# A change to a kernel

A Trainium2 kernel in raw Bass. Each change is traced through the code before it is run; then its result is given, and at the end why.

## The inputs

From the reference program:

~~~python
kernel_name = 'mk_gnn_preln_d4_gnn_r64_228c9c'
~~~

The reference program's inputs, by name, type and shape:

~~~text
x: float32 [100000, 64]
src: int32 [25000]
dst: int32 [25000]
edge_attr_64: float32 [25000, 64]
L0_gnn_memory_weights: float32 [64]
L0_gnn_gru_w_ih: float32 [192, 64]
L0_gnn_gru_w_hh: float32 [192, 64]
L0_gnn_gru_b_ih: float32 [192]
L0_gnn_gru_b_hh: float32 [192]
L0_gnn_wt_w: float32 [4096, 64]
L0_gnn_wt_b: float32 [4096]
L0_gnn_gcn_bias: float32 [64]
L1_gnn_W1: float32 [64, 128]
L1_gnn_b1: float32 [128]
L1_gnn_W2: float32 [128, 64]
L1_gnn_b2: float32 [64]
L2_gnn_W_self: float32 [64, 64]
L2_gnn_W_neigh: float32 [64, 64]
L2_gnn_bias: float32 [64]
L3_gnn_W_att: float32 [4, 64, 64]
L3_gnn_a_src: float32 [4, 64]
L3_gnn_a_dst: float32 [4, 64]
L3_gnn_W_g: float32 [64, 64]
L3_gnn_b_g: float32 [64]
L3_gnn_W_w: float32 [128, 64]
L3_gnn_b_w: float32 [64]
~~~

## The kernel

This version passes the check below. Parts that the changes do not touch are left out, as marked.

~~~python
import numpy as np
import concourse.bass as bass
from concourse import mybir
F32 = mybir.dt.float32
I32 = mybir.dt.int32
ALU = mybir.AluOpType
ACT = mybir.ActivationFunctionType
AX = mybir.AxisListType
N, E, D = 100000, 25000, 64
P = 125
T = E // P
G = 5
GC = T // G
UC = 8
GU = GC // UC
HALF = GC // 2
# ... lines 17 to 19 left out
DU = DC // UC
HC, HU = DC // 2, DU // 2
LONE = 5
DENSE_STAGES = (1,)
RK = 4
HEADS = 4
# ... lines 26 to 30 left out
_NORM, _MOMENTS = 8, 7
def _turn(dense=False, **edge):
    chunk = {"dl": 32, "ds0": 32, "ds1": 32, "df": 1, "dr": 2, "std": 3, "o": 2 * DU,
             "dve": 2 * _NORM + _MOMENTS + 2} if dense else {}
    return {k: edge.get(k, 0) + chunk.get(k, 0) for k in {**edge, **chunk}}
TURN = {
    "rows": _turn(True, gx=16 * HALF, hc=1, std=1, o=GU, dve=_NORM),
# ... lines 38 to 44 stand in the diff
BY_BUFFER = {"xl0": 32, "xl1": 32}
DST_TURN = [
    _turn(True, gd=16 * HALF, xu=1, o=GU, dve=_NORM + 3, std=1),
    {**BY_BUFFER, "xu": 1, "o": GU},
    {**BY_BUFFER, "zl": 32, "xu": 1, "o": GU},
    {"dve": 1, "xu": 1},
    {**BY_BUFFER, "xu": 1, "o": GU, "dve": 1},
]
class Seen:
    def __init__(self):
        self.n, self.g, self.per, self.start = {name: 1 for name in COUNT_FROM_ONE}, None, {}, {}
    def add(self, name, k=1):
        self.n[name] = self.n.get(name, 0) + k
        return self.value(name)
# ... lines 59 to 61 left out
    def by_pairs(self, engine, per, body):
        with engine.Fori(0, G // 2) as k:
            self.enter(k, {name: v if name in ("xl0", "xl1") else 2 * v for name, v in per.items()})
            body(k * 2, 0)
            body(k * 2 + 1, 1)
            self.leave(G // 2)
# ... lines 68 to 70 left out
    def leave(self, turns):
        got = {k: v - self.start.get(k, 0) for k, v in self.n.items() if v != self.start.get(k, 0)}
        assert got == {k: v for k, v in self.per.items() if v}, (got, self.per)
        for k, v in got.items():
            self.n[k] += v * (turns - 1)
        self.g, self.per = None, {}
COUNT_FROM_ONE = ("o", "zu", "am", "hc", "df", "dr", "xu", "ds1")
def gnn_kernel(nc, a, out):
# ... lines 79 to 89 left out
    zt = nc.dram_tensor("zt", (E, D), F32, kind="Internal").ap()
    xt_v = xt.rearrange("(p t) d -> p t d", p=P)
    zt_v = zt.rearrange("(p t) d -> p t d", p=P)
# ... lines 93 to 99 left out
    Xs = sb("Xs", [P, T, D])
    Y = sb("Y", [128, T, D])
    tmpA = sb("tmpA", [P, GC, D])
    tmpB = sb("tmpB", [P, GC, D])
    xdg = sb("xdg", [P, GC, D])
# ... lines 105 to 110 left out
    HT = sb("HT", [128, 2, 512])
    YT = sb("YT", [128, 2, 512])
# ... lines 113 to 126 left out
    S = sb("S", [P, T, HEADS])
# ... lines 128 to 163 left out
    gru = tmpB[0:64, 0:4, :]
    gsm = sb("gsm", [64, 12])
    wtb = din[0:64, 0:2, :]
    BROW_L0, BROW_DENSE, BROW_L1, BROW_L2, BROW_END = range(5)
    W_L0, W_SELF, W_NEIGH, W_ATT, W_HOP = 0, 1, 2, 3, 7
# ... lines 169 to 176 left out
    ones_b = sb("ones_b", [3, P], BF16)
    parts_b = sb("parts_b", [3, 5, D], BF16)
    part = sb("part", [1, 3, 5 * D], BF16)
    rest = sb("rest", [1, 5 * D])
    bcol = sb("bcol", [P, 12])
    mcol = sb("mcol", [P, 16])
    psT = [nc.alloc_psum_tensor(f"psT{i}", [128, 512], F32) for i in range(2)]
    psM = [nc.alloc_psum_tensor(f"psM{i}", [128, 512], F32) for i in range(2)]
# ... lines 185 to 190 stand in the diff
    s_rl = sem("rank_dst_loaded")
    s_ru = sem("rank_dst_used")
    s_rc = sem("rank_chain")
    s_bad = sem("disorder_counted")
    s_nb = sem("disorder_summed")
    s_turns = sem("turns_ready")
# ... lines 197 to 226 left out
    s_xu = sem("dst_rows_updated")
    s_zs = sem("self_parts_stored")
# ... lines 229 to 232 left out
    s_h = sem("h_ready")
# ... lines 234 to 239 left out
    s_ou = sem("unit_used")
# ... lines 241 to 255 left out
    PARTS = [(0, 120), (120, P)]
# ... lines 257 to 299 left out
    def cols(t, g, lo=0, n=GC):
        return t[0:P, bass.ds(g * GC + lo, n)] if len(t.shape) == 2 else t[0:P, bass.ds(g * GC + lo, n), :]
# ... lines 302 to 306 left out
    def unit_rows(ps):
        return ps[0:P, :].rearrange("p (c d) -> p c d", d=D)
    with nc.Block() as block:
        @block.sync
        def _(sp):
            see = Seen()
            def await_(semaphore, count):
                sp.wait_ge(semaphore, count)
                sp.nop(nofuse=True)
            def await_both(semaphores, count):
                for semaphore in semaphores:
                    await_(semaphore, count)
            def dense_load(c):
                for lo, hi in PARTS:
                    sp.dma_start(din[lo:hi, :, :], x_v[lo:hi, bass.ts(c, DC), :]).then_inc(s_dl, 16)
            def dense_store(c):
                for z in range(2):
                    await_(s_dr, see.add("dr"))
                    for lo, hi in PARTS:
                        sp.dma_start(out_v[lo:hi, bass.ds(c * DC + HC * z, HC), :], dout[lo:hi, HC * z:HC * z + HC, :]).then_inc(s_ds[z], 16)
            def dense_stored(chunks):
                for z in range(2):
                    await_(s_ds[z], 32 * (chunks + 1) if z == 0 else 32 * chunks + 1)
            def x_load(g, b):
                for lo, hi in PARTS:
                    sp.dma_start(xd[b][lo:hi, :, :], xt_v[lo:hi, bass.ts(g, GC), :]).then_inc(s_xl[b], 16)
            def x_store(g, b, buffers=xd):
                for lo, hi in PARTS:
                    sp.dma_start(xt_v[lo:hi, bass.ts(g, GC), :], buffers[b][lo:hi, :, :]).then_inc(s_xs, 16)
                await_(s_xs, see.add("xs", 32))
            sp.wait_ge(s_preset, 3)
            for lo, hi in PARTS:
                sp.dma_start(dst_i[lo:hi, :], dst_in[lo:hi, :]).then_inc(s_raw, 16)
                sp.dma_start(src_i[lo:hi, :], src_in[lo:hi, :]).then_inc(s_raw, 16)
            sp.dma_start(next_i[0:P - 1, :], dst_in[1:P, 0:1], allow_slow_non_contiguous=True).then_inc(s_raw, 16)
            for dst, src in loads:
                sp.dma_start(dst, src, allow_slow_non_contiguous=True).then_inc(s_in, 16)
            for lo, hi in PARTS:
                sp.dma_start(node_tab.rearrange("(p n) c -> p (n c)", p=P)[lo:hi, :],
                             tmpA[lo:hi, 0:25, :].rearrange("p a b -> p (a b)")).then_inc(s_ds[0], 16)
            sp.wait_ge(s_raw, 80)
            for lo, hi in PARTS:
                sp.dma_start(src_v[lo:hi, :], src_i[lo:hi, :]).then_inc(s_rawc, 16)
                sp.dma_start(dst_v[lo:hi, :], dst_i[lo:hi, :]).then_inc(s_rawc, 16)
            sp.wait_ge(s_turns, 1)
            rank_turns = sp.value_load(turns_i[0:1, 0:1], min_val=1, max_val=E // RK)
            with sp.Fori(0, rank_turns) as k:
                await_(s_ru, k + 1)
                sp.dma_start(near_i[:, :], a["dst"].rearrange("(a m) -> a m", a=1)[:, bass.ts(k, RK)].to_broadcast([P, RK])).then_inc(s_rl, 16)
            sp.wait_ge(s_rank, 1)
            for lo, hi in PARTS:
                sp.dma_start(rank_v[lo:hi, :], rank_i[lo:hi, :]).then_inc(s_rs, 16)
            sp.wait_ge(s_perm, 1)
            for lo, hi in PARTS:
                sp.dma_start(src_i[lo:hi, :], src_v[lo:hi, :]).then_inc(s_edges, 16)
                sp.dma_start(dst_i[lo:hi, :], dst_v[lo:hi, :]).then_inc(s_edges, 16)
# ... lines 363 to 365 left out
            for k in range(3):
                sp.dma_start(parts_b[k:k + 1, :, :].rearrange("p a b -> p (a b)"), part[:, k, :]).then_inc(s_parts, 16)
            sp.wait_ge(s_set, 1)
            dense_load(0)
            def chunk(c, last=False):
                await_(s_df, see.add("df"))
                if not last:
                    dense_load(c + 1)
                dense_store(c)
            for phase, turns in (("rows", G), ("lone", LONE), ("table", G)):
                with sp.Fori(0, turns) as g:
                    see.enter(g, {"df": 1, "dr": 2})
                    chunk(g + FIRST_CHUNK[phase])
                    see.leave(turns)
            for stage in range(STAGES):
                if stage == 1:
                    sp.wait_ge(s_st, 1)
                    sp.wait_ge(s_perm, 2)
# ... lines 384 to 409 stand in the diff
                def dst_rows(g, b):
                    last = isinstance(g, int) and g == G - 1
                    if stage > 0 and not last:
                        x_load(g + 1, 1 - b)
                    await_(s_xu, see.add("xu"))
                    if stage == 2 and not last:
# ... lines 416 to 418 left out
                    else:
                        await_both(s_out, see.add("out", 16 * HALF))
                if stage == 3:
                    for g in range(G):
                        sp.wait_ge(s_xu, see.add("xu"))
                        for lo, hi in PARTS:
                            sp.dma_start(gt_v[lo:hi, g * GC:(g + 1) * GC, :], Y[lo:hi, g * GC:(g + 1) * GC, :]).then_inc(s_g1, 16)
                    continue
                if stage == 0:
                    def first_rows(g, b):
                        await_(s_df, see.add("df"))
                        dense_load(g + FIRST_CHUNK["dst"] + 1)
                        await_(s_xu, see.add("xu"))
                        x_store(g, b, xd0)
                        dense_store(g + FIRST_CHUNK["dst"])
                    see.by_pairs(sp, {"xu": 1, "xs": 32, "df": 1, "dr": 2}, first_rows)
# ... lines 435 to 444 left out
        def _(pool):
# ... lines 446 to 448 left out
            nc.gpsimd.memset(tmpA[:, :, :], 0.0).then_inc(s_preset, 1)
            nc.gpsimd.memset(ones[:, :], 1.0).then_inc(s_preset, 1)
            nc.gpsimd.memset(BV[:, :, :], 0.0).then_inc(s_preset, 1)
            nc.gpsimd.memset(ones_b[:, :], 1.0).then_inc(s_preset, 1)
            nc.gpsimd.iota(rep_i[:, :], pattern=[[1, T]], base=-NOREP, channel_multiplier=T).then_inc(s_preset, 1)
            nc.gpsimd.memset(epsc[:, :], EPS).then_inc(s_preset, 1)
            for k, semaphore in enumerate((s_o, s_ou, s_zu, s_am, s_hc, s_df, s_dr, s_xu, s_ru, s_ds[1])):
# ... lines 456 to 458 left out
            nc.gpsimd.affine_select(out=ident[:, :], in_=ident[:, :], compare_op=ALU.not_equal, fill=1.0,
                                    base=0, pattern=[[-1, 128]], channel_multiplier=1).then_inc(s_preset, 1)
            def cut_carry_matrices():
                pool.wait_ge(s_kraw, 3)
                nc.gpsimd.affine_select(out=Kc[:, :], in_=Kc[:, :], compare_op=ALU.is_ge, fill=0.0,
                                        base=-1, pattern=[[1, P]], channel_multiplier=-1).then_inc(s_kcut, 1)
                for m in (Bm, KP):
                    nc.gpsimd.affine_select(out=m[:, :], in_=m[:, :], compare_op=ALU.is_ge, fill=0.0,
                                            base=-1, pattern=[[-1, P]], channel_multiplier=1).then_inc(s_kcut, 1)
# ... lines 468 to 473 left out
            def group(g, before, semaphores, issue):
                for z in range(2):
                    if before > 0:
                        pool.wait_ge(semaphores[z], 16 * HALF * before)
                    for t in range(g * GC + z * HALF, g * GC + (z + 1) * HALF):
                        issue(t, semaphores[z])
            def await_(semaphore, count):
                pool.wait_ge(semaphore, count)
                pool.nop(nofuse=True)
# ... lines 483 to 486 left out
            with pool.Fori(0, move_turns) as t:
                for dst, src in ((move_rank, rank_v), (move_src, src_in), (move_dst, dst_in)):
                    nc.gpsimd.dma_start(dst[:, :], src[:, bass.ts(t, 1)], allow_slow_non_contiguous=True).then_inc(s_ml, 16)
                await_(s_ml, t * 48 + 48)
                scatter(src_s, E, move_rank, 0, move_src[:, :], s_mo)
                scatter(dst_s, E, move_rank, 0, move_dst[:, :], s_mo)
                await_(s_mo, t * 32 + 32)
            nc.gpsimd.memset(bcol[:, 11:12], 0.0).then_inc(s_perm, 1)
            def permute_attr():
                pool.wait_ge(s_eac, 16)
                with pool.Fori(0, move_turns) as t:
                    nc.gpsimd.dma_start(move_rank[:, :], rank_v[:, bass.ts(t, 1)], allow_slow_non_contiguous=True).then_inc(s_al, 16)
                    nc.gpsimd.dma_start(move_ea[:, :], ea_in[:, bass.ts(t, 1), :].rearrange("p a d -> p (a d)")).then_inc(s_al, 16)
                    await_(s_al, t * 32 + 32)
                    scatter(ea_s, E, move_rank, 0, move_ea[:, :], s_ao)
                    await_(s_ao, t * 16 + 16)
# ... lines 503 to 539 left out
            for g in range(G):
                pool.wait_ge(s_xu, 6 * G + g + 2)
                group(g, g, s_out, lambda t, s: scatter(out, N, sct_i, t, xd[g % 2][:, t - g * GC, :], s))
            for z in range(2):
                pool.wait_ge(s_out[z], 16 * HALF * G)
        @block.tensor
        def _(pe):
# ... lines 547 to 551 left out
            nc.tensor.matmul(psS[0:P, 0:1], ones[0:P, 0:P], bad[:, 0:1], start=True, stop=True).then_inc(s_nb, 1)
            pe.wait_ge(s_in, NLOAD)
            pe.wait_ge(s_preset, 10)
            done(nc.tensor.transpose(psO[0][:, 0:64], wtb.rearrange("p a b -> p (a b)"), ident[0:64, 0:64]))
# ... lines 556 to 559 left out
            done(nc.tensor.matmul(psS[:, 0:64], ones[0:64, :], diag[0:64, 0, 0:64], start=True, stop=True))
            done(nc.tensor.matmul(psO[1][0:1, 0:64], b1c[:, 1:2], W2[:, :], start=True, stop=True))
            done(nc.tensor.matmul(psO[1][0:1, 64:128], bgc[:, :], wwt[:, 1, :], start=True, stop=True))
            pe.wait_ge(s_act, 4)
            for h in range(HEADS):
                done(nc.tensor.matmul(psM[0][:, 64 * h:64 * h + 64], HT[0:64, 0, 128 * h:128 * h + 128],
                                      wwt[:, 0, :], start=True, stop=True))
            done(nc.tensor.matmul(psM[0][:, 256:320], HT[0:64, 1, 0:128], wwt[:, 1, :], start=True, stop=True))
            pe.wait_ge(s_c1, 1)
            done(nc.tensor.matmul(psO[1][0:P, 128:192], ones[0:1, 0:P], carry[0:1, :], start=True, stop=True))
            pe.wait_ge(s_ids, 2)
            done(nc.tensor.matmul(psS[0:P, 64:64 + P], ones[0:P, 0:P], diag[:, 1, :], start=True, stop=True))
            done(nc.tensor.matmul(psS[0:P, 192:192 + P], ones[0:P, 0:P], diag[:, 2, :], start=True, stop=True))
            pe.wait_ge(s_cnt, 1)
            pe.wait_ge(s_kcut, 3)
            done(nc.tensor.matmul(psS[0:P, 320:321], Kc[:, :], invdeg[:, T - 1:T], start=True, stop=True))
            done(nc.tensor.transpose(psS[0:1, 384:384 + P], c8[:, 0:1], ident[0:P, 0:P]))
            def transposes(src, col, bank):
# ... lines 578 to 602 stand in the diff
                pe.wait_ge(s_h, see.add("h"))
                for k in range(n + 1):
                    if k < n:
                        transposes(src, UC * k, k % 2)
                    if k >= 1:
                        u = k - 1
                        free_result(u)
                        pe.wait_ge(s_ht, see.add("ht"))
                        for q in range(UC // 2):
# ... lines 612 to 628 stand in the diff
                        transposes(src, col + UC * k, k % 2)
                    if 1 <= k <= n:
                        u = k - 1
                        pe.wait_ge(s_ht, see.add("ht"))
# ... lines 633 to 639 stand in the diff
                for u in range(n):
                    if u + 1 < n:
                        transposes(src, UC * (u + 1), (u + 1) % 2)
                    pe.wait_ge(s_ht, see.add("ht"))
                    for z in range(2):
                        half = slice(64 * z, 64 * z + 64)
# ... lines 646 to 652 stand in the diff
                            last = nc.tensor.matmul(psO[u % 2][0:P, 128 * q + 64 * z:128 * q + 64 * z + 64],
                                                    YT[:, z, q * P:(q + 1) * P], W2[:, :], start=False,
                                                    stop=(q == UC // 2 - 1 and z == 1))
                    last.then_inc(s_o, 1)
            def messages(n):
                for u in range(n):
                    src = tmpA if u % 2 == 0 else tmpB
                    pe.wait_ge(s_h, see.add("h"))
                    for k in range(HEADS + 1):
                        if k < HEADS:
                            transposes(src, UC * k, k % 2)
                        if k >= 1:
# ... lines 665 to 668 left out
                            for q in range(UC // 2):
                                last = nc.tensor.matmul(psZ[0:P, 128 * q:128 * q + 128], HT[:, h % 2, q * P:(q + 1) * P],
                                                        BW[:, W_ATT + h, :], start=(h == 0 and q == 0),
                                                       stop=(h == HEADS - 1 and q == UC // 2 - 1))
                            last.then_inc(s_am, 1)
            def carries(kinds, stage):
                for kind in kinds:
                    pe.wait_ge(s_ct, see.add("ct"))
                    if kind == "sum":
                        last = nc.tensor.matmul(psS[0:P, 0:D], Kc[:, :], Y[0:P, T - 1, :], start=True, stop=True)
                    elif kind == "messages":
                        last = nc.tensor.matmul(psS[0:P, 0:D], Kc[:, :], Xs[:, T - 1, :], start=True, stop=True)
                    elif kind == "den":
                        last = nc.tensor.matmul(psS[0:P, 0:HEADS], Kc[:, :], Sd[:, T - 1, :], start=True, stop=True)
                    elif kind == "hold":
                        last = nc.tensor.matmul(psS[0:P, 0:HEADS], Bm[:, :], Sd[:, 0, :], start=True, stop=True)
                    else:
                        last = nc.tensor.matmul(psS[0:P, 0:HEADS * P], ones[0:P, 0:P], diag[:, :, :], start=True, stop=True)
                    last.then_inc(s_cp, 1)
# ... lines 688 to 690 left out
            def dense_relu():
                for half in range(2):
                    relu_units(dh, HC * half, HU, BROW_END)
# ... lines 694 to 697 left out
            with pe.Fori(0, G) as g:
                see.enter(g, turn(CHUNK, h=1, ht=GU, o=GU))
                dense_lin()
                lin(tmpA, 0, GU, W_L0, BROW_L0)
                dense_relu()
                see.leave(G)
            for turns in (LONE, G):
                with pe.Fori(0, turns) as g:
# ... lines 706 to 708 left out
                    see.leave(turns)
            for stage in range(STAGES):
                if stage > 0:
                    per = {1: {}, 2: {"h": 2, "ht": 2 * GU, "o": 2 * GU, "y": GU}, 3: {"h": 2, "ht": 2 * GU, "o": 2 * GU},
                           4: {"h": GU, "ht": HEADS * GU, "zu": GU}}[stage]
                    with pe.Fori(0, G) as g:
                        see.enter(g, turn(CHUNK if stage in DENSE_STAGES else {}, **per))
                        if stage in DENSE_STAGES:
# ... lines 717 to 724 stand in the diff
                        elif stage == 4:
                            messages(GU)
                        see.leave(G)
                carries(CARRY[stage], stage)
                if stage == 1:
                    see.by_pairs(pe, {"h": 1, "ht": GU, "y": 2 * GU, "o": GU}, lambda g, b: mlp_units((tmpA, tmpB)[b], GU))
                elif stage != 3:
                    with pe.Fori(0, G) as g:
                        see.enter(g, turn(CHUNK if stage == 0 else {}, h=1, ht=GU, o=GU))
                        if stage == 0:
                            dense_lin()
                            lin(tmpA, 0, GU, W_L0, BROW_L0)
                            dense_relu()
                        elif stage == 2:
                            lin(tmpB, 0, GU, W_NEIGH, None)
                        else:
                            lin(tmpA, 0, GU, W_HOP, BROW_END)
                        see.leave(G)
# ... lines 743 to 745 left out
        def _(act):
# ... lines 747 to 753 left out
            nc.scalar.activation(HT[0:64, 0, :], psT[0][0:64, :], ACT.Copy).then_inc(s_act, 1)
            nc.scalar.activation(HT[0:64, 1, 0:128], psT[1][0:64, 0:128], ACT.Copy).then_inc(s_act, 1)
            act.wait_ge(s_gate, 3)
            nc.scalar.activation(dinvd[:, :], dinvd[:, :], ACT.Sqrt).then_inc(s_act, 1)
            act.wait_ge(s_pe, 14)
            def evac(bank):
                act.wait_ge(s_tr, see.add("tr"))
                nc.scalar.activation(HT[:, bank, 0:4 * P], psT[bank][:, 0:4 * P], ACT.Copy).then_inc(s_ht, 1)
# ... lines 762 to 776 stand in the diff
                    if k >= 1:
                        relu(k - 1)
            def mlp_units(n):
                for k in range(n + 1):
                    if k < n:
                        free_transposed(k)
                        evac(k % 2)
                    if k >= 1:
                        o = see.value("o") - (2 if k < n else 1)
                        act.wait_ge(s_o, o)
                        for z in range(2):
                            act.wait_ge(s_m, see.add("m"))
                            nc.scalar.activation(YT[:, z, 0:4 * P], psM[z][:, 0:4 * P], ACT.Relu, bias=b1c[:, 0:1]).then_inc(s_y, 1)
# ... lines 790 to 797 left out
            def roots(n, k=sm):
                act.wait_ge(s_var, see.add("var"))
                nc.scalar.activation(k[:, 5, 0:n], k[:, 2, 0:n], ACT.Sqrt, bias=epsc[:, 0:1], scale=1.0 / D).then_inc(s_std, 1)
            def copy_h(dst, src):
                nc.scalar.activation(dst, src, ACT.Copy).then_inc(s_hc, 1)
# ... lines 803 to 820 left out
            with act.Fori(0, G) as g:
                see.enter(g, turn(CHUNK, h=1, tr=GU, o=GU, var=1))
                dense_lin()
                roots(GC)
                act.wait_ge(s_h, see.value("h") - 1)
                see.add("h")
                copy_h(cols(Y, g), tmpA[:, :, :])
                roots(HC)
                lin(GU)
                roots(HC)
                dense_relu(False)
                see.leave(G)
            with act.Fori(0, LONE) as g:
                see.enter(g, CHUNK)
                dense()
                see.leave(LONE)
            with act.Fori(0, G) as g:
                see.enter(g, turn(CHUNK, gt=16 * HALF))
                dense()
                both(act, s_gt, see.add("gt", 16 * HALF))
                nc.scalar.activation(cols(dinvs, g), Tg[:, bass.ts(g, GC), 1], ACT.Sqrt, bias=ones[0:P, 0:1]).then_inc(s_std, 1)
                see.leave(G)
            for stage in range(STAGES):
                if stage > 0:
                    per = {1: {"var": 1}, 2: {"var": 2, "h": 2, "tr": 2 * GU, "o": 2 * GU, "m": GU},
                           3: {"var": 2, "h": 2, "tr": 2 * GU, "o": 2 * GU}, 4: {"h": GU, "tr": HEADS * GU, "am": HEADS * GU}}[stage]
# ... lines 847 to 853 stand in the diff
                            roots(GC)
                            lin(GU)
                        if stage in (2, 3):
# ... lines 857 to 872 stand in the diff
                        see.leave(G - end)
                    if end:
                        src_work(G - 1, last=True)
                if stage != 3:
                    with act.Fori(0, G) as g:
                        see.enter(g, turn(CHUNK if stage == 0 else {}, h=1, tr=GU, o=GU, **({"m": 2 * GU} if stage == 1 else {"var": 1} if stage == 0 else {})))
                        see.add("h")
                        if stage == 0:
                            dense_lin()
                            roots(GC)
                            roots(HC)
                            lin(GU)
                            roots(HC)
                            dense_relu(False)
                        elif stage == 1:
                            mlp_units(GU)
                        else:
                            lin(GU)
                        see.leave(G)
# ... lines 892 to 895 left out
        def _(dve):
            see = Seen()
            v = nc.vector
            def chain(ins):
                ins.then_inc(s_dve, 1)
                see.add("dve")
# ... lines 902 to 995 left out
            v.tensor_tensor(carry[0:1, :], psO[1][0:1, 0:64], bwr[:, 1, :], ALU.add).then_inc(s_c1, 1)
# ... lines 997 to 1037 left out
            v.tensor_scalar(Kc[:, :], psS[0:P, 64:64 + P], dstf[:, T - 1:T], None, ALU.is_equal).then_inc(s_kraw, 1)
            v.tensor_scalar(KP[:, :], psS[0:P, 192:192 + P], dstf[:, 0:1], None, ALU.is_equal).then_inc(s_kraw, 1)
            v.tensor_scalar(Bm[:, :], psS[0:P, 192:192 + P], dstf[:, 0:1], c8[:, 1:2], ALU.is_equal, ALU.mult).then_inc(s_kraw, 1)
# ... lines 1041 to 1062 left out
            def wide(col, n):
                return col.unsqueeze(2).to_broadcast([P, n, D])
            def moments(x, n, k, meanwhile=None):
                for j in range(n):
                    last = v.bn_stats(st[:, j, :], x(j))
                step(last)
                chain(v.tensor_tensor(k[:, 0, :], st[:, 0:n, 1], st[:, 0:n, 4], ALU.add))
                chain(v.tensor_tensor(k[:, 1, :], st[:, 0:n, 1], st[:, 0:n, 4], ALU.subtract))
                chain(v.tensor_tensor(k[:, 2, :], st[:, 0:n, 2], st[:, 0:n, 5], ALU.add))
                settle()
                chain(v.tensor_scalar(k[:, 4, :], k[:, 0, :], 0.5, None, ALU.mult))
                chain(v.scalar_tensor_tensor(k[:, 3, :], k[:, 1, :], D / 4.0, k[:, 1, :], ALU.mult, ALU.mult))
                settle()
                v.tensor_tensor(k[:, 2, :], k[:, 2, :], k[:, 3, :], ALU.add).then_inc(s_var, 1)
                if meanwhile is not None:
# ... lines 1078 to 1086 stand in the diff
                if signal is None:
                    step(ins)
                else:
                    ins.then_inc(signal, 1)
            def group_cols(t, g):
# ... lines 1092 to 1101 stand in the diff
            def half_units(t, z):
                return lambda k: t[:, HC * z + UC * k:HC * z + UC * k + UC, :]
            def dense_moments():
                dve.wait_ge(s_dl, see.add("dl", 32))
                moments(buffer_cols(din), DC, smd)
            def dense_h(z):
                cut = slice(HC * z, HC * z + HC)
                step(v.tensor_tensor(dh[:, cut, :], din[:, cut, :], wide(smd[:, 4, cut], HC), ALU.subtract))
                v.scalar_tensor_tensor(dh[:, cut, :], dh[:, cut, :], 0.0, wide(smd[:, 5, cut], HC), ALU.max, ALU.mult).then_inc(s_h, 1)
            def dense_add(z):
                n = see.add(f"ds{z}", 32)
                dve.wait_ge(s_ds[z], n if z == 0 else n - 32)
                add_units(half_units(dout, z), HU, base=half_units(din, z))
            def dense_norm(z):
                norm_relu(half(dout, z), half(dh, z)(None), HC, signal=s_h)
            def dense_end(ahead=True):
                if ahead:
                    dense_moments()
                for z in range(2):
                    add_units(half_units(dout, z), HU)
                    mark("dr")
# ... lines 1123 to 1135 left out
            HEAD = T - GC
# ... lines 1137 to 1170 left out
            def softmax():
# ... lines 1172 to 1192 left out
                v.tensor_tensor(S[:, :, :], S[:, :, :], Sd[:, :, :], ALU.subtract).then_inc(s_ex, 1)
# ... lines 1194 to 1203 left out
            def weighted(g, u):
                dst = (tmpA if u % 2 == 0 else tmpB)[:, 0:HEADS * UC, :].rearrange("p (h c) d -> p h c d", h=HEADS)
                for h in range(HEADS):
                    last = v.tensor_tensor(dst[:, h, :, :], cols(Xs, g, UC * u, UC),
                                           S[:, bass.ds(g * GC + UC * u, UC), h:h + 1].to_broadcast([P, UC, D]), ALU.mult)
                last.then_inc(s_h, 1)
            def take_messages(g, u):
                dve.wait_ge(s_am, see.add("am", HEADS))
                v.tensor_scalar(cols(Xs, g, UC * u, UC), unit_rows(psZ), 1.0, None, ALU.mult).then_inc(s_zu, 1)
            def src_norm(stage, g):
                both(dve, s_gx, see.add("gx", 16 * HALF))
                rows = group_cols(Xs, g)
                if stage == 1:
                    norm_relu(rows, tmpA[:, :, :], GC)
                    chain(v.tensor_tensor(cols(Xs, g), cols(Xs, g), c1b[:, :].unsqueeze(1).to_broadcast([P, GC, D]), ALU.add))
                    step(v.tensor_tensor(cols(Y, g), cols(Y, g), tmpA[:, :, :], ALU.add))
# ... lines 1220 to 1227 stand in the diff
                dve.wait_ge(s_std, see.add("std"))
                step(v.reciprocal(cols(dinvs, g), cols(dinvs, g)))
                chain(v.tensor_tensor(cols(Y, g), cols(Y, g), wide(cols(dinvs, g), GC), ALU.mult))
            def all_messages(g):
                for u in range(GU + 1):
                    if u < GU:
                        weighted(g, u)
                    if u >= 1:
                        take_messages(g, u - 1)
            def take_scores(dst, g):
                for k in range(GU):
                    dve.wait_ge(s_o, see.add("o"))
# ... lines 1240 to 1252 stand in the diff
            def dst_work(stage, g, b):
                rows = xd0[b] if stage == 0 else xd[b]
                at = lambda k: rows[:, UC * k:UC * k + UC, :]
                if stage == 0:
                    dense_start()
                    both(dve, s_gd, see.add("gd", 16 * HALF))
                elif stage == 1:
                    if not (isinstance(g, int) and g == G - 1):
                        copy_sums(g + 1, 1 - b)
                elif stage == 2:
                    v.tensor_tensor(tmpB[:, :, :], cols(Y, g), wide(cols(invdeg, g), GC), ALU.mult).then_inc(s_h, 1)
                    dve.wait_ge(s_zl, see.add("zl", 32))
                elif stage == 4:
                    v.tensor_tensor(tmpA[:, :, :], cols(Y, g), wide(cols(invdeg, g), GC), ALU.mult).then_inc(s_h, 1)
                if stage in (1, 2, 4):
                    dve.wait_ge(s_xl[b], see.add(f"xl{b}", 32))
                if stage == 0:
                    norm_relu(buffer_cols(rows), tmpA[:, :, :], GC, scale=cols(dinvd, g))
                    step(v.tensor_tensor(tmpA[:, :, :], tmpA[:, :, :], cols(Y, g), ALU.add))
                    v.tensor_tensor(tmpA[:, :, :], tmpA[:, :, :], wide(cols(dinvd, g), GC), ALU.mult).then_inc(s_h, 1)
                    dense_norm(0)
                    add_units(at, GU)
                elif stage == 1:
                    add_units(at, GU)
                elif stage == 2:
                    add_units(lambda k: tmpA[:, UC * k:UC * k + UC, :], GU)
# ... lines 1279 to 1292 left out
            with dve.Fori(0, G) as g:
# ... lines 1294 to 1297 left out
                src_units(g)
                dense_norm(1)
                dense_end()
                see.leave(G)
            with dve.Fori(0, LONE) as g:
                see.enter(g, TURN["lone"])
                dense()
                see.leave(LONE)
            dve.wait_ge(s_hc, see.value("hc"))
            with dve.Fori(0, G) as g:
# ... lines 1308 to 1310 left out
                see.leave(G)
            for stage in range(STAGES):
                if stage == 1:
                    dve.wait_ge(s_ea, 32 * G)
                if stage > 0:
                    def src_work(g, **chunk):
# ... lines 1317 to 1323 stand in the diff
                                scan_sums(Y, Xs, 0, HEAD)
# ... lines 1325 to 1340 stand in the diff
                        see.leave(G - 1)
                    src_work(G - 1, **({"ahead": False} if stage == DENSE_STAGES[-1] else {}))
                if stage in (0, 2, 3):
                    dve.wait_ge(s_hc, see.value("hc"))
                settle()
                if stage == 4:
                    both(dve, s_gx, 16 * HALF * G * 5)
                    dve.wait_ge(s_zu, GU * G + 1)
                lo = HEAD if stage == 3 else 0
                scan_sums(Y, Xs if stage == 3 else Y, lo, T)
                carry_sums(Y)
                if stage == 4:
                    scan_sums(Xs, Xs, 0, T)
                    carry_sums(Xs)
# ... lines 1355 to 1360 stand in the diff
                    step(v.memset(Y[:, :, :], 0.0))
                mark("st")
                if stage == 3:
                    softmax()
_INS = ['x', 'src', 'dst', 'edge_attr_64', 'L0_gnn_memory_weights', 'L0_gnn_gru_w_ih', 'L0_gnn_gru_b_ih',
# ... lines 1366 to 1380 left out
~~~

## The check

Each version is built for the chip and then run in the instruction-level simulator with its race detector on. The run must end, and the outputs must be finite and agree with the reference within bounds. A version can fail by a data race, a semaphore race, a deadlock, NaN or inf, wrong values, a read of memory that it has not written, or a refusal by the build. The simulator fills memory that was never written with NaN and refuses most reads of bytes that still belong to an earlier tile. The race detector takes semaphore waits and drains, with what follows from them, as order. Queue order serves between TensorE's matmuls and transposes, except in the row-tile case below; on another engine it does not order a compute instruction's write after an earlier compute instruction's read, whatever the distance. It also counts as data races, when nothing orders them, two engines on one PSUM bank and 32-partition quadrant, reads included; two matmuls from different row tiles of one tiling mode into one bank and quadrant; and two Pool instructions in which different Q7 cores both read or both write the same 16 partitions, the cores being counted from each operand's start partition. A wait on an engine's compute instruction covers its earlier compute instructions. Most reads of SBUF or PSUM bytes last written under another tensor's name are refused, padding included.

## Change 1, to the kernel above

~~~diff
--- before.py
+++ after.py
@@ -38,7 +38,7 @@
     "lone": _turn(True),
     "table": _turn(True, gt=16 * HALF, std=1, dve=3),
     1: _turn(1 in DENSE_STAGES, gx=16 * HALF, std=1, dve=_NORM + 3),
-    2: _turn(2 in DENSE_STAGES, gx=16 * HALF, hc=1, std=2, o=2 * GU, dve=2 * _NORM, xl0=32, xu=1),
+    2: _turn(2 in DENSE_STAGES, gx=16 * HALF, hc=1, std=2, o=2 * GU, dve=2 * _NORM, xl0=32, xu=1, zs=32),
     3: _turn(3 in DENSE_STAGES, gx=16 * HALF, hc=1, std=2, o=2 * GU, dve=2 * _NORM, xl0=32, xu=1),
     4: _turn(am=HEADS * GU),
 }
@@ -185,6 +185,7 @@
     psO = [nc.alloc_psum_tensor(f"psO{i}", [128, 512], F32) for i in range(2)]
     psZ = nc.alloc_psum_tensor("psZ", [128, 512], F32)
     psS = nc.alloc_psum_tensor("psS", [128, 512], F32)
+    ring = psO + [psZ, psS]
     s_raw = sem("edges_loaded")
     s_rawc = sem("edges_copied")
     s_eac = sem("edge_attr_copied")
@@ -384,26 +385,29 @@
                     for g in range(G):
                         for lo, hi in PARTS:
                             sp.dma_start(Y[lo:hi, g * GC:(g + 1) * GC, :], ea_v[lo:hi, g * GC:(g + 1) * GC, :]).then_inc(s_ea, 16)
-                src_turn = {**({"df": 1, "dr": 2} if stage in DENSE_STAGES else {}),
-                            **({"xu": 1} if stage in (2, 3) else {}), **({"zs": 32} if stage == 2 else {})}
-                end = stage == DENSE_STAGES[-1]
+                src_turn = {**({"df": 1, "dr": 2} if stage in DENSE_STAGES else {}), **({"xu": 1} if stage in (2, 3) else {})}
                 def src_work(g, last=False):
-                    if stage in (2, 3):
+                    if stage == 2:
+                        await_(s_xu, see.add("xu"))
+                        for lo, hi in PARTS:
+                            sp.dma_start(zt_v[lo:hi, bass.ts(g, GC), :], tmpB[lo:hi, :, :]).then_inc(s_zs, 16)
+                        if not last:
+                            x_load(g + 1, 0)
+                    elif stage == 3:
                         x_load(g, 0)
                         await_(s_xu, see.add("xu"))
-                    if stage == 2:
-                        for lo, hi in PARTS:
-                            sp.dma_start(zt_v[lo:hi, bass.ts(g, GC), :], xdg[lo:hi, :, :]).then_inc(s_zs, 16)
-                        await_(s_zs, see.add("zs", 32))
                     if stage in DENSE_STAGES:
                         chunk(g + FIRST_CHUNK[stage], last)
+                if stage == 2:
+                    x_load(0, 0)
                 if src_turn:
-                    with sp.Fori(0, G - end) as g:
+                    with sp.Fori(0, G - 1) as g:
                         see.enter(g, src_turn)
                         src_work(g)
-                        see.leave(G - end)
-                    if end:
-                        src_work(G - 1, last=True)
+                        see.leave(G - 1)
+                    src_work(G - 1, last=stage in (2, DENSE_STAGES[-1]))
+                if stage == 2:
+                    sp.wait_ge(s_zs, 32 * G)
                 def z_load(g):
                     for lo, hi in PARTS:
                         sp.dma_start(tmpA[lo:hi, :, :], zt_v[lo:hi, bass.ts(g, GC), :]).then_inc(s_zl, 16)
@@ -578,25 +582,26 @@
                 for q in range(UC // 2):
                     last = nc.tensor.transpose(psT[bank][:, q * P:(q + 1) * P], pairs(src, col + 2 * q), ident[0:P, 0:P])
                 last.then_inc(s_tr, 1)
-            def bias(k, r):
+            def bias(bank, r):
                 if r is not None:
-                    nc.tensor.matmul(psO[k % 2][0:P, :], ones_b[:, :], parts_b[:, r:r + 1, :].to_broadcast([3, UC, D]),
+                    nc.tensor.matmul(bank[0:P, :], ones_b[:, :], parts_b[:, r:r + 1, :].to_broadcast([3, UC, D]),
                                      start=True, stop=False)
-            def free_result(k):
+            def free_result(k, banks=2):
                 n = see.add("o") - 1
-                pe.wait_ge(s_ou, n if k == 0 else n - 1)
-            def lin(src, col, n, w, r):
+                pe.wait_ge(s_ou, n if k == 0 else n - (banks - 1))
+            def lin(src, col, n, w, r, at=0, banks=psO):
                 pe.wait_ge(s_h, see.add("h"))
                 for k in range(n + 1):
                     if k < n:
                         transposes(src, col + UC * k, k % 2)
                     if k >= 1:
                         u = k - 1
-                        free_result(u)
-                        bias(u, r)
+                        bank = banks[(at + u) % len(banks)]
+                        free_result(at + u, len(banks))
+                        bias(bank, r)
                         pe.wait_ge(s_ht, see.add("ht"))
                         for q in range(UC // 2):
-                            last = nc.tensor.matmul(psO[u % 2][0:P, 128 * q:128 * q + 128], HT[:, u % 2, q * P:(q + 1) * P],
+                            last = nc.tensor.matmul(bank[0:P, 128 * q:128 * q + 128], HT[:, u % 2, q * P:(q + 1) * P],
                                                     BW[:, w, :], start=(r is None and q == 0), stop=(q == UC // 2 - 1))
                         last.then_inc(s_o, 1)
             def score(src, n, v):
@@ -612,17 +617,18 @@
                             last = nc.tensor.matmul(psO[u % 2][0:P, 8 * q:8 * q + 8], HT[:, u % 2, q * P:(q + 1) * P],
                                                     BV[:, v, :], start=True, stop=True)
                         last.then_inc(s_o, 1)
-            def back(u, r):
-                free_result(u)
+            def back(u, r, at, banks):
+                bank = banks[(at + u) % len(banks)]
+                free_result(at + u, len(banks))
                 pe.wait_ge(s_y, see.add("y"))
                 for q in range(UC // 2):
-                    last = nc.tensor.matmul(psO[u % 2][0:P, 128 * q:128 * q + 128], YT[:, u % 2, q * P:(q + 1) * P],
+                    last = nc.tensor.matmul(bank[0:P, 128 * q:128 * q + 128], YT[:, u % 2, q * P:(q + 1) * P],
                                             ident[:, :], is_transpose=True, start=(q == 0), stop=(r is None and q == UC // 2 - 1))
                 if r is not None:
-                    last = nc.tensor.matmul(psO[u % 2][0:P, :], ones_b[:, :], parts_b[:, r:r + 1, :].to_broadcast([3, UC, D]),
+                    last = nc.tensor.matmul(bank[0:P, :], ones_b[:, :], parts_b[:, r:r + 1, :].to_broadcast([3, UC, D]),
                                             start=False, stop=True)
                 last.then_inc(s_o, 1)
-            def relu_units(src, col, n, r):
+            def relu_units(src, col, n, r, at=0, banks=psO):
                 pe.wait_ge(s_h, see.add("h"))
                 for k in range(n + 2):
                     if k < n:
@@ -633,7 +639,7 @@
                         nc.tensor.matmul(psM[u % 2][:, 0:4 * P], BW[:, W_SELF, :], HT[:, u % 2, 0:4 * P],
                                          start=True, stop=True).then_inc(s_m, 1)
                     if k >= 2:
-                        back(k - 2, r)
+                        back(k - 2, r, at, banks)
             def mlp_units(src, n):
                 pe.wait_ge(s_h, see.add("h"))
                 transposes(src, 0, 0)
@@ -646,7 +652,7 @@
                         nc.tensor.matmul(psM[z][:, 0:4 * P], W1[half, :], HT[half, u % 2, 0:4 * P],
                                          start=True, stop=True).then_inc(s_m, 1)
                     free_result(u)
-                    bias(u, BROW_L1)
+                    bias(psO[u % 2], BROW_L1)
                     for z in range(2):
                         pe.wait_ge(s_y, see.add("y"))
                         for q in range(UC // 2):
@@ -717,8 +723,8 @@
                             dense_lin()
                             dense_relu()
                         if stage == 2:
-                            relu_units(tmpA, 0, GU, None)
-                            lin(tmpB, 0, GU, W_SELF, BROW_L2)
+                            lin(tmpB, 0, GU, W_SELF, BROW_L2, 0, ring)
+                            relu_units(tmpA, 0, GU, None, GU, ring)
                         elif stage == 3:
                             score(tmpB, GU, 1)
                             score(tmpA, GU, 0)
@@ -762,15 +768,19 @@
             def free_transposed(k):
                 n = see.add("o") - 1
                 act.wait_ge(s_o, n if k == 0 else n - 1)
-            def lin(n):
+            def lin(n, between=None):
                 for k in range(n):
+                    if k == 2 and between:
+                        between()
                     free_transposed(k)
                     evac(k % 2)
             def relu(u):
                 act.wait_ge(s_m, see.add("m"))
                 nc.scalar.activation(YT[:, u % 2, 0:4 * P], psM[u % 2][:, 0:4 * P], ACT.Relu, bias=b2c[:, 0:1]).then_inc(s_y, 1)
-            def relu_units(n):
+            def relu_units(n, between=None):
                 for k in range(n + 1):
+                    if k == 2 and between:
+                        between()
                     if k < n:
                         free_transposed(k)
                         evac(k % 2)
@@ -847,7 +857,9 @@
                     def src_work(g, last=False):
                         if stage in DENSE_STAGES:
                             dense(last)
-                        if stage < 4:
+                        if stage == 2:
+                            lin(GU, lambda: roots(GC))
+                        elif stage < 4:
                             roots(GC)
                         if stage == 3:
                             see.add("h")
@@ -857,16 +869,18 @@
                             act.wait_ge(s_h, see.add("h"))
                             copy_h(cols(Xs if stage == 3 else Y, g), tmpA[:, :, :])
                         if stage == 2:
-                            roots(GC)
-                            see.add("h")
-                            relu_units(GU)
-                            lin(GU)
+                            if not last:
+                                see.add("h")
+                            relu_units(GU, None if last else lambda: roots(GC))
                         elif stage == 3:
                             lin(GU)
                         elif stage == 4:
                             see.add("h", GU)
                             messages(GU)
-                    end = stage == DENSE_STAGES[-1]
+                    end = stage in (2, DENSE_STAGES[-1])
+                    if stage == 2:
+                        roots(GC)
+                        see.add("h")
                     with act.Fori(0, G - end) as g:
                         see.enter(g, turn(CHUNK if stage in DENSE_STAGES else {}, **per))
                         src_work(g)
@@ -1078,9 +1092,13 @@
                     meanwhile()
                 dve.wait_ge(s_std, see.add("std"))
                 step(v.reciprocal(k[:, 5, :], k[:, 5, :]))
-            def norm_relu(x, dst, n, scale=None, signal=None):
+            def norm_relu(x, dst, n, scale=None, signal=None, free=None):
                 k = sm[:, :, 0:n]
-                moments(x, n, k, lambda: chain(v.tensor_tensor(dst, x(None), wide(k[:, 4, :], n), ALU.subtract)))
+                def subtract_mean():
+                    if free:
+                        free()
+                    chain(v.tensor_tensor(dst, x(None), wide(k[:, 4, :], n), ALU.subtract))
+                moments(x, n, k, subtract_mean)
                 if scale is not None:
                     step(v.tensor_tensor(k[:, 5, :], k[:, 5, :], scale, ALU.mult))
                 ins = v.scalar_tensor_tensor(dst, dst, 0.0, wide(k[:, 5, :], n), ALU.max, ALU.mult)
@@ -1092,10 +1110,10 @@
                 return lambda j: cols(t, g) if j is None else t[0:P, g * GC + j, :]
             def buffer_cols(t):
                 return lambda j: t[:, :, :] if j is None else t[:, j, :]
-            def add_units(at, n, base=None, free=None):
+            def add_units(at, n, base=None, first=0, banks=psO):
                 for k in range(n):
                     dve.wait_ge(s_o, see.add("o"))
-                    v.tensor_tensor(at(k), (base or at)(k), unit_rows(psO[k % 2]), ALU.add).then_inc(s_ou, 1)
+                    v.tensor_tensor(at(k), (base or at)(k), unit_rows(banks[(first + k) % len(banks)]), ALU.add).then_inc(s_ou, 1)
                 dve.wait_ge(s_ou, see.value("o"))
             def half(t, z):
                 return lambda j: t[:, HC * z:HC * z + HC, :] if j is None else t[:, HC * z + j, :]
@@ -1220,8 +1238,8 @@
                 else:
                     dve.wait_ge(s_hc, see.add("hc") - 1)
                     norm_relu(rows, tmpA[:, :, :], GC, signal=s_h)
-            def src_units(g):
-                add_units(lambda k: cols(Xs, g, UC * k, UC), GU)
+            def src_units(g, at=0, banks=psO):
+                add_units(lambda k: cols(Xs, g, UC * k, UC), GU, None, at, banks)
             def table_rows(g):
                 both(dve, s_gt, see.add("gt", 16 * HALF))
                 chain(v.tensor_scalar(cols(rep_i, g), Tg[:, bass.ts(g, GC), 0], float(NOREP), None, ALU.add))
@@ -1240,13 +1258,13 @@
                     v.tensor_scalar(cols(dst, g, UC * k, UC), psO[k % 2][0:P, 0:UC * HEADS].rearrange("p (c h) -> p c h", h=HEADS),
                                     1.0, None, ALU.mult).then_inc(s_ou, 1)
                 dve.wait_ge(s_ou, see.value("o"))
-            def dst_ahead(g):
+            def dst_ahead(free=None):
                 dve.wait_ge(s_xl[0], see.add("xl0", 32))
-                norm_relu(buffer_cols(xdg), tmpB[:, :, :], GC, signal=s_h)
+                norm_relu(buffer_cols(xdg), tmpB[:, :, :], GC, signal=s_h, free=free)
             def take_self_parts():
                 for k in range(GU):
                     dve.wait_ge(s_o, see.add("o"))
-                    v.tensor_scalar(xdg[:, UC * k:UC * k + UC, :], unit_rows(psO[k % 2]), 1.0, None, ALU.mult).then_inc(s_ou, 1)
+                    v.tensor_scalar(tmpB[:, UC * k:UC * k + UC, :], unit_rows(ring[k % len(ring)]), 1.0, None, ALU.mult).then_inc(s_ou, 1)
                 dve.wait_ge(s_ou, see.value("o"))
             def copy_sums(g, b):
                 v.tensor_scalar((tmpA, tmpB)[b][:, :, :], cols(Y, g), 1.0, None, ALU.mult).then_inc(s_h, 1)
@@ -1317,7 +1335,7 @@
                         if stage in DENSE_STAGES:
                             dense(**chunk)
                         if stage == 3:
-                            dst_ahead(g)
+                            dst_ahead()
                             mark("xu")
                             if isinstance(g, int):
                                 dve.wait_ge(s_hc, see.value("hc"))
@@ -1325,16 +1343,18 @@
                         if stage < 4:
                             src_norm(stage, g)
                         if stage == 2:
-                            dst_ahead(g)
-                        if stage == 2:
-                            src_units(g)
                             take_self_parts()
                             mark("xu")
+                            if not isinstance(g, int):
+                                dst_ahead(lambda: dve.wait_ge(s_zs, see.add("zs", 32)))
+                            src_units(g, GU, ring)
                         elif stage == 3:
                             take_scores(Sd, g)
                             take_scores(S, g)
                         elif stage == 4:
                             all_messages(g)
+                    if stage == 2:
+                        dst_ahead()
                     with dve.Fori(0, G - 1) as g:
                         see.enter(g, TURN[stage])
                         src_work(g)
@@ -1355,6 +1375,8 @@
                 mark("sum")
                 if stage == 1:
                     copy_sums(0, 0)
+                elif stage == 2:
+                    dve.wait_ge(s_zs, see.add("zs", 32))
                 see.by_pairs(dve, DST_TURN[stage], lambda g, b: dst_work(stage, g, b))
                 if stage == 3:
                     dve.wait_ge(s_g1, 32 * G)
~~~

### Trace

**Step 1, the hunks.**
- TURN[2] gains zs=32 for the DVE turn.
- `ring = psO + [psZ, psS]` names four existing PSUM banks.
- SP: xdg is loaded one group ahead, tmpB instead of xdg is stored to zt, the s_zs wait moves behind the stage's source loop, and the loops become G-1 turns plus a static one.
- PE: `bias`, `free_result`, `lin`, `back` and `relu_units` take banks and an offset. In stage 2 `lin(tmpB)` now precedes `relu_units(tmpA)`, both over the ring.
- ACT: `between` hooks, one `roots` ahead of the loop, and the last turn peeled.
- DVE: a `free` hook before the mean subtraction, `add_units` with first/banks, `take_self_parts` into tmpB, `dst_ahead` one group early, and a final s_zs wait.

Sizes: T=200, GC=40, GU=5, G=5.

**Step 2, turn counts.** `see.leave` asserts exact counts.
- DVE, stage 2 turn: `src_norm` gives gx, hc 1, std 1 and dve 8 (one step, three chains, two chains, the subtraction, the reciprocal). `take_self_parts` gives o 5. The mark gives xu 1. `dst_ahead` gives xl0 32, std 1, dve 8, zs 32. `src_units` gives o 5. This matches TURN[2].
- SP: `src_turn` is {"xu": 1}, and `x_load` adds nothing to `see`.
- ACT: h is one (copy) plus one (`if not last`), var 2, tr 10, o 10, m 5. This equals `per`.
- PE keeps h 2, ht 10, o 10, y 5.

No assertion fires.

**Step 3, s_h and s_var over the stage.** DVE produces h in the order dst_ahead(0), src_norm(0), dst_ahead(1), src_norm(1) and so on, ten in all. PE consumes lin, relu, lin, relu, so each wait names the right increment. ACT adds one before the loop, so its copy in turn 0 waits for the second, src_norm(0). In turn 3 it waits for the eighth; in the last, static turn for the tenth, and there `if not last` skips the extra add. For var ACT takes 1 + 2·4 + 1 = 10, and DVE gives ten. Both agree.

**Step 4, ring arithmetic.** Turn units 0..4 of lin take ring 0,1,2,3,0. Relu with at=5 takes ring 1,2,3,0,1. `take_self_parts` reads `ring[k % len(ring)]`, and `src_units(g, GU, ring)` reads (5+k)%4, the same sequences.

For overall unit j, n = 1+j. `n - (banks - 1)` is j-2, and s_ou starts at 1, so units up to j-4 have been taken. That is the previous user of the bank. Unit 0 of each turn waits for n, so everything from the earlier turn has been taken; units 1..3 follow it on PE. No bank is written while DVE reads it.

With two banks the formula reduces to n-1, as in every default call.

**Step 5, psS and psZ against other users.** Could stage 1's carry in psS still be read when unit 3 writes it? PE enters stage 2 after s_h from dst_ahead(0), which DVE issues after its stage 1 carry reads and their consumers. Stage 2's own carry waits s_ct, issued after `src_units(4)` ended with `dve.wait_ge(s_ou, ...)`. psZ is next used in messages, gated by a later s_h. Start flags: the bias has start=True over 512 columns; `back` with r None starts at q==0. Each bank holds one group, so one group's first matmul does not clear another's written bits.

**Step 6, does the new order stall?** Turn 0: ACT runs evac 0 and 1, then `roots` waits var from src_norm(0). DVE reaches src_norm after dst_ahead(0) and needs only gx, hc and std, nothing from PE. ACT then does evac 2..4. PE unit 4 needs unit 0 taken, and DVE is then in `take_self_parts`.

ACT copies, then evac 0, evac 1, relu(0), then `roots` at k=2, waiting var from dst_ahead(1). DVE gets there after lin's five results and xu. xl0 comes from SP after that xu, and the `free` wait needs SP's store, also after xu. DVE waits std, ACT supplies it. Meanwhile PE's back(0) needs unit 1 taken, which is already so. Unit 9 needs unit 5 taken, by src_units, which waits for nothing of ACT beyond the finished `roots`.

Last turn: no dst_ahead and no hook in `relu_units`, so the counts end level. The stage does not hang.

**Step 7, tmpB.** `take_self_parts` writes columns 8k..8k+7 after s_o of unit k. PE's transposes of those columns precede that matmul in TensorE's program order. SP stores after xu. dst_ahead(g+1) overwrites only after `see.add("zs", 32)`, i.e. 32(g+1), both parts of store g. Store g+1 needs a later xu, so no other increment can meet the wait; the Trainium skill's DMA page says only the full count means landed, and each wait asks for the full count. After the loop the count stands at 128, and `elif stage == 2:` waits 160 before `dst_work` writes tmpB. The first dst_ahead(0) follows stage 1's `add_units`, which waited every mlp result, so no transpose of tmpB is left.

**Step 8, xdg.** `x_load(g + 1, 0)` follows xu(g), and DVE marks that after both reads of xdg in dst_ahead(g). Load 0 sits where the old first load stood, after stage 1's SP work. Loads run 0, then 1..4 from turns 0..3; `last` suppresses a sixth. DVE waits on xl0 five times. Each load is issued after the previous wait passed, so s_xl[0] is unambiguous.

**Step 9, HT, YT, psT, psM.** `free_transposed(0)` of relu waits all lin results, so HT is free. At k=2 it waits back(0), which needs HT unit 1 and y(0), both given before the hook. relu(2) writes YT[0] after back(0) is known done. psT[0] is rewritten after lin's ht waits; psM[0] of unit 2 after y(0).

**Step 10, tmpA at the end of stage 2.** xu(4) now comes before src_units(4), so SP can pass `sp.wait_ge(s_zs, 32 * G)` while PE still transposes tmpA. Does `z_load(0)` overwrite it? Its call site is among SP lines 435 to 444, left out. DVE marks "sum" after src_units(4), hc and the carries, and a wait on that before the load would order it. Whether SP has it is not printed, and the verdict cannot rest on either reading. Within the loop, src_norm(g+1) writes tmpA after src_units(g) and the s_hc wait, so those are ordered.

Likewise, whether `scan_sums` uses tmpB before the 160 wait is not printed.

**Step 11, remaining places.** Stage 3 on SP now runs four turns plus a static `src_work(4)` with last False, the same instructions. Stage 1 is as before. sm is shared by the two norms; the `step` after bn_stats covers earlier DVE instructions, and ACT writes row 5 only after var. DVE reads one PSUM operand per instruction. The dropped `free=` argument of `add_units` has no printed caller.

**Step 12, forecast.** Nothing printed fails. The riskiest new access is the early dst_ahead(g+1) writing tmpB, closed by `dst_ahead(lambda: dve.wait_ge(s_zs, see.add("zs", 32)))`. What remains is the unprinted order before `z_load(0)`; if absent, it would show as a data race on tmpA. The forecast is a pass.

Verdict before the run: it passes the check (chance of passing: 70 in 100).

### Result

The version passed the check.

## Why change 1 passed

A near version failed with a data race:

~~~text
RaceCondition: Single-core race (core 0)
WRITE(tmpB) without proper synchronization with prior op READ(tmpB) that updates self_parts_stored to 144, but this WRITE only waited on self_parts_stored >= 128. The prior op is SDMA packets on HWDGE queue of SP (qSPDynamicHW) engines 0,1,2,3,4,5,6,7,8,9,10,11,12,13,14 (#261 on engine 0).
Prior Instruction I-687 :  SP DMACopy out=[dt.float32@zt_set+10240:[[12800, 120], [1, 2560]]] in=[dt.float32@tmpB_set:[[2560, 120], [1, 2560]]] queue=qSPDynamicHW mode=Copy oob_is_err=True cce_op=AluOpType.bypass single_packet=False ant_dge_precooked=True  update:S[self_parts_stored]+=16
[cut]
~~~

From that version to this one:

~~~diff
--- before.py
+++ after.py
@@ -1376,4 +1376,6 @@
                 if stage == 1:
                     copy_sums(0, 0)
+                elif stage == 2:
+                    dve.wait_ge(s_zs, see.add("zs", 32))
                 see.by_pairs(dve, DST_TURN[stage], lambda g, b: dst_work(stage, g, b))
                 if stage == 3:
~~~

The change stores `tmpB` to `zt` instead of `xdg`, so an SP DMA now reads a buffer that DVE soon rewrites. Inside the loop each `dst_ahead` waits through its `free` hook before subtracting the mean into `tmpB`. That covers stores 0 to 3, up to 4 · 32 = 128. The last, static turn skips `dst_ahead`, so store 4 is awaited by nobody on DVE in the loop.

The next writer is likely `v.tensor_tensor(tmpB[:, :, :], cols(Y, g), ...)` in `dst_work`, stage 2; the message does not name it. Its later `dve.wait_ge(s_zl, ...)` comes too late, and SP's own `sp.wait_ge(s_zs, 32 * G)` holds SP, not DVE. The added `elif stage == 2:` wait closes it: `see.add("zs", 32)` gives 160.

The near version lacks exactly that wait. Its message names a read of `tmpB` raising the count to 144 against a wait of 128, with output offset 10240 = 4 · 40 · 64, which is group 4's first part. The rule comes from the check and the message: a DVE write needs a wait covering an SP DMA's earlier read of the same bytes. The Trainium skill's DMA page adds that only the full increment means a DMA is done. In the earlier kernel the store read `xdg` and SP awaited each one in its turn.

On a chip. No chip run of this version is shown, and a pass in the simulator leaves that open.

The trace in hindsight. The forecast was right. Step 7 decided it: it counts 128 after the loop and finds the wait for 160 before `dst_work` writes `tmpB`, the very gap the near run shows. Step 12 ranks the loop's early `dst_ahead` as riskiest; the near run broke at the wait after the loop, which step 7 had already closed. Step 10 rested on left-out lines, and so did the question whether `scan_sums` uses `tmpB`; the pass shows that the checker found no race at either place, without showing why.

To carry over. When a DMA store's source moves to a buffer that a loop reuses and the last turn is peeled, check that the final store too is covered by a wait on the engine that next writes the buffer, directly or through what follows from another engine's wait. A wait on the issuing queue alone does not hold that engine.
